# A change to a kernel

A Trainium2 kernel in Tile. Each change is traced through the code before it is run; then its result is given, and at the end why.

## The inputs

From the reference program:

~~~python
kernel_name = 'mk_adaln_ffn_d1_seqx_r2_033c92'
~~~

The reference program's inputs, by name, type and shape:

~~~text
x: float32 [32, 128, 2048]
condB_codebook: float32 [32]
L0_cond_weight: float32 [2048, 2048]
L0_cond_scale_log: float32 [2048, 16, 1]
L0_cond_lora_A: float32 [64, 2048]
L0_cond_lora_B: float32 [2048, 64]
L0_ffn_W_base: float32 [2048, 2048]
L0_ffn_b_base: float32 [2048]
L0_ffn_A_w: float32 [16, 2048]
L0_ffn_B_w: float32 [2048, 16]
L0_ffn_router_w: float32 [8, 2048]
L0_ffn_cores: float32 [8, 16, 16]
~~~

## The kernel

This version passes the check below.

~~~python
from contextlib import ExitStack
import concourse.bass as bass
import concourse.tile as tile
from concourse import mybir
from concourse.bass import ts
from concourse.masks import make_identity
from concourse._compat import with_exitstack
F32 = mybir.dt.float32
BF16 = mybir.dt.bfloat16
U16 = mybir.dt.uint16
I32 = mybir.dt.int32
AF = mybir.ActivationFunctionType
ALU = mybir.AluOpType
AX = mybir.AxisListType
PSUM = bass.MemoryType.PSUM
DRAM = bass.MemoryType.DRAM
P = 128
BIG = 3.0e38
LORA_SCALE = 32.0 / 64.0
MIX_SCALE = 32.0 / 16.0
def quantizer_tables(nc, work, const, psum, cb):
    K = cb.shape[1]
    T = K - 1
    levels = K.bit_length() - 1
    assert K == 1 << levels
    top = work.tile([P, 1], F32, name="top")
    nc.vector.tensor_reduce(top, cb, AX.X, ALU.max, apply_absolute_value=True)
    nc.vector.tensor_scalar(top, top, 1e-8, None, ALU.max)
    rtop = work.tile([P, 1], F32, name="rtop")
    nc.vector.reciprocal(rtop, top)
    nc.vector.tensor_scalar(cb, cb, rtop, None, ALU.mult)
    t = work.tile([P, T], F32, name="t")
    nc.vector.tensor_tensor(t, cb[:, 0:T], cb[:, 1:K], ALU.add)
    nc.vector.tensor_scalar(t, t, 0.5, None, ALU.mult)
    lo = work.tile([P, 1], F32, name="lo0")
    hi = work.tile([P, 1], F32, name="hi0")
    nc.vector.memset(lo, -BIG)
    nc.vector.memset(hi, BIG)
    for d in range(levels):
        n = 1 << d
        first, apart = (K >> (d + 1)) - 1, K >> d
        node = t[:, first : first + (n - 1) * apart + 1 : apart]
        lo2 = work.tile([P, n, 2], F32, name=f"lo{d + 1}")
        hi2 = work.tile([P, n, 2], F32, name=f"hi{d + 1}")
        nc.vector.tensor_copy(lo2[:, :, 0], lo)
        nc.vector.tensor_tensor(lo2[:, :, 1], lo, node, ALU.max)
        nc.vector.tensor_tensor(hi2[:, :, 0], hi, node, ALU.min)
        nc.vector.tensor_copy(hi2[:, :, 1], hi)
        lo, hi = (a.rearrange("p n c -> p (n c)") for a in (lo2, hi2))
    before = work.tile([P, T, T], F32, name="before")
    nc.gpsimd.memset(before, 0.0)
    for m in range(1, T):
        nc.gpsimd.memset(before[:, m, 0:m], 1.0)
    place = work.tile([P, T], F32, name="place")
    nc.vector.tensor_reduce(place, before, AX.X, ALU.add)
    def inner(a, n):
        return a.unsqueeze(1).to_broadcast([P, n, a.shape[1]])
    def outer(a, n):
        return a.unsqueeze(2).to_broadcast([P, a.shape[1], n])
    less = work.tile([P, T, T], F32, name="less")
    nc.vector.tensor_tensor(less, inner(t, T), outer(t, T), ALU.is_equal)
    nc.vector.tensor_tensor(before, before, less, ALU.mult)
    nc.vector.tensor_tensor(less, inner(t, T), outer(t, T), ALU.is_lt)
    nc.vector.tensor_tensor(less, less, before, ALU.add)
    rank = work.tile([P, T], F32, name="rank")
    nc.vector.tensor_reduce(rank, less, AX.X, ALU.add)
    nc.vector.tensor_tensor(less, inner(rank, T), outer(place, T), ALU.is_equal)
    nc.vector.tensor_tensor(less, less, inner(t, T), ALU.mult)
    tsort = work.tile([P, T], F32, name="tsort")
    nc.vector.tensor_reduce(tsort, less, AX.X, ALU.add)
    leaf = work.tile([P, T, K], F32, name="leaf")
    below = work.tile([P, T, K], F32, name="below")
    nc.vector.tensor_tensor(leaf, outer(tsort, K), inner(lo, T), ALU.is_ge)
    nc.vector.tensor_tensor(below, outer(tsort, K), inner(hi, T), ALU.is_lt)
    nc.vector.tensor_tensor(leaf, leaf, below, ALU.mult)
    nc.vector.tensor_tensor(leaf, leaf, inner(cb, T), ALU.mult)
    step = psum.tile([P, T], F32, name="step")
    nc.vector.tensor_reduce(step, leaf, AX.X, ALU.add)
    neg_t = const.tile([P, T], F32, name="neg_t")
    nc.vector.tensor_scalar(neg_t, tsort, -1.0, 0.0, ALU.mult, ALU.add)
    return neg_t, step
def exp_exact(nc, work, out, x):
    shape = list(x.shape)
    v = nc.vector
    v.tensor_scalar(x, x, -87.0, 88.0, ALU.max, ALU.min)
    k = work.tile(shape, F32, name="exp_k")
    half = 1.5 * 2.0**23
    v.tensor_scalar(k, x, 1.44269504088896341, half, ALU.mult, ALU.add)
    v.tensor_scalar(k, k, half, None, ALU.subtract)
    r = work.tile(shape, F32, name="exp_r")
    v.scalar_tensor_tensor(r, k, -0.693359375, x, ALU.mult, ALU.add)
    v.scalar_tensor_tensor(r, k, 2.12194440e-4, r, ALU.mult, ALU.add)
    y = work.tile(shape, F32, name="exp_y")
    v.tensor_scalar(y, r, 1.9875691500e-4, None, ALU.mult)
    for c in (1.3981999507e-3, 8.3334519073e-3, 4.1665795894e-2, 1.6666665459e-1, 5.0000001201e-1):
        v.scalar_tensor_tensor(y, y, c, r, ALU.add, ALU.mult)
    v.tensor_tensor(y, y, r, ALU.mult)
    v.tensor_tensor(y, y, r, ALU.add)
    bits = work.tile(shape, I32, name="exp_bits")
    v.tensor_scalar(bits, k, 127.0, float(1 << 23), ALU.add, ALU.mult)
    v.scalar_tensor_tensor(out, y, 1.0, bits.bitcast(F32), ALU.add, ALU.mult)
@with_exitstack
def adaln_ffn_kernel(
    ctx: ExitStack,
    tc: tile.TileContext,
    xT: bass.AP,
    codebook: bass.AP,
    weight: bass.AP,
    scale_log: bass.AP,
    lora_A: bass.AP,
    lora_B: bass.AP,
    lora_BT: bass.AP,
    wbT: bass.AP,
    bias: bass.AP,
    raT: bass.AP,
    bwT: bass.AP,
    cores: bass.AP,
    outT: bass.AP,
):
    nc = tc.nc
    D, N = xT.shape
    NS, _, NM, _ = weight.shape
    NQ = wbT.shape[0]
    OQ = wbT.shape[3]
    O = NQ * OQ
    NOB = O // P
    NI = D // P
    R = lora_A.shape[0]
    NRA = raT.shape[2]
    Q = bwT.shape[0]
    E = NRA - Q
    K = codebook.shape[0]
    T = K - 1
    TB = 512
    NTB = N // TB
    NSUB = TB // P
    F = NM * P
    const = ctx.enter_context(tc.tile_pool(name="const", bufs=1))
    big = ctx.enter_context(tc.tile_pool(name="big", bufs=NQ))
    dram = ctx.enter_context(tc.tile_pool(name="dram", bufs=1, space=DRAM))
    rac = const.tile([P, NS, NRA], F32, name="rac")
    wc_dram = [dram.tile([P, NS, OQ], F32, name=f"wc_dram{oq}") for oq in range(NQ)]
    with ExitStack() as sa:
        sa.enter_context(tc.manual_schedule())
        psum_t = sa.enter_context(tc.tile_pool(name="psum_t", bufs=1, space=PSUM))
        psum_d = sa.enter_context(tc.tile_pool(name="psum_d", bufs=1, space=PSUM))
        psum_m = sa.enter_context(tc.tile_pool(name="psum_m", bufs=3, space=PSUM))
        ca = sa.enter_context(tc.tile_pool(name="ca", bufs=1))
        scale = ca.tile([P, NS, NM], F32, name="scale")
        rscale = ca.tile([P, NS, NM], F32, name="rscale")
        wpool = sa.enter_context(tc.tile_pool(name="wpool", bufs=2))
        lora_BT_sb = ca.tile([R, NM, P], F32, name="lora_BT_sb")
        strips = {}
        def load(s):
            w = wpool.tile([P, NM, P], F32, tag="w", name=f"w_{s}")
            nc.sync.dma_start(w, weight[s])
            la = wpool.tile([R, P], F32, tag="la", name=f"la_{s}", bufs=3)
            nc.sync.dma_start(la, lora_A[:, ts(s, P)])
            strips[s] = {"w": w, "la": la}
        with tc.tile_pool(name="tables", bufs=1) as tables:
            log = tables.tile([P, NS * NM], F32, name="log")
            nc.scalar.dma_start(log, scale_log.rearrange("p s m -> p (s m)"))
            nc.scalar.dma_start(lora_BT_sb, lora_BT.rearrange("r (m p) -> r m p", p=P))
            cb = const.tile([P, K], F32, name="cb")
            nc.sync.dma_start(cb, codebook.partition_broadcast(P))
            load(0)
            load(1)
            exp_exact(nc, tables, scale.rearrange("p s m -> p (s m)"), log)
            nc.vector.reciprocal(rscale, scale)
            neg_t, step = quantizer_tables(nc, tables, const, psum_t, cb)
        apool = sa.enter_context(tc.tile_pool(name="apool", bufs=3))
        mpool = sa.enter_context(tc.tile_pool(name="mpool", bufs=2))
        spool = sa.enter_context(tc.tile_pool(name="spool", bufs=2))
        lora_B_sb = ca.tile([P, NM, R], F32, name="lora_B_sb")
        nc.sync.dma_start(lora_B_sb, lora_B.rearrange("(m p) r -> p m r", p=P))
        ra_sb = ca.tile([P, NM, NRA], F32, name="ra_sb")
        nc.sync.dma_start(ra_sb, raT)
        wb = []
        for oq in range(NQ):
            b = big.tile([P, NM, OQ], F32, tag="big", name=f"wb_{oq}")
            for h in range(2):
                m = ts(h, NM // 2)
                (nc.sync if h == 0 else nc.scalar).dma_start(b[:, m, :], wbT[oq][:, m, :])
            wb.append(b)
        def delta(s):
            d = psum_d.tile([P, NM, P], F32, tag="d", name=f"d_{s}")
            for m in range(NM):
                nc.tensor.matmul(
                    d[:, m, :], lora_BT_sb[:, m, :], strips[s]["la"], start=True, stop=True
                )
            strips[s]["d"] = d
        def normalize(s):
            w = strips[s]["w"]
            a = apool.tile([P, NM, P], F32, tag="a", name=f"a_{s}")
            nc.gpsimd.tensor_copy(a.rearrange("p m i -> p (m i)"), cb[:, 0:1].to_broadcast([P, F]))
            strips[s]["a"] = a
            nc.vector.scalar_tensor_tensor(
                w, strips[s]["d"], LORA_SCALE, w, ALU.mult, ALU.add
            )
            nc.gpsimd.tensor_tensor(
                w, w, rscale[:, s, :].unsqueeze(2).to_broadcast([P, NM, P]), ALU.mult
            )
        def quantize(s, at):
            q = strips[s]["w"].rearrange("p m i -> p (m i)")
            a = strips[s]["a"].rearrange("p m i -> p (m i)")
            for r in range(T):
                above = mpool.tile([P, F], BF16, tag="above", name=f"above_{s}_{r}")
                nc.scalar.activation(above, q, AF.Relu, bias=neg_t[:, r : r + 1])
                nc.vector.copy_predicated(
                    a, above.bitcast(U16), step[:, r : r + 1].to_broadcast([P, F])
                )
                for do in at.get(r, []):
                    do()
        def straight_through(s):
            w, a = strips[s]["w"], strips[s]["a"]
            nc.gpsimd.tensor_tensor(a, a, w, ALU.subtract)
            nc.gpsimd.tensor_tensor(a, a, w, ALU.add)
            nc.gpsimd.tensor_tensor(
                a, a, scale[:, s, :].unsqueeze(2).to_broadcast([P, NM, P]), ALU.mult
            )
        lora_c = ca.tile([R, O + NRA], F32, name="lora_c")
        def columns(oq):
            return slice(oq * OQ, (oq + 1) * OQ) if oq < NQ else slice(O, O + NRA)
        def rhs(oq, m):
            return wb[oq][:, m, :] if oq < NQ else ra_sb[:, m, :]
        def lora_columns(oq):
            c = columns(oq)
            n = c.stop - c.start
            ps = psum_m.tile([P, OQ], F32, tag="m", name=f"lc_{oq}")
            for m in range(NM):
                nc.tensor.matmul(
                    ps[:R, :n], lora_B_sb[:, m, :], rhs(oq, m), start=(m == 0), stop=(m == NM - 1)
                )
            nc.scalar.mul(lora_c[:, c], ps[:R, :n], LORA_SCALE)
        def multiply(s, oq):
            c = columns(oq)
            n = c.stop - c.start
            ps = psum_m.tile([P, OQ], F32, tag="m", name=f"m_{s}_{oq}")
            for m in range(NM):
                nc.tensor.matmul(
                    ps[:, :n], strips[s]["a"][:, m, :], rhs(oq, m), start=(m == 0), stop=False
                )
            nc.tensor.matmul(ps[:, :n], strips[s]["la"], lora_c[:, c], start=False, stop=True)
            strips[s][oq] = ps
        def keep(s, oq):
            ps = strips[s][oq]
            if oq == NQ:
                nc.scalar.copy(rac[:, s, :], ps[:, :NRA])
                return
            out = spool.tile([P, OQ], F32, tag="out", name=f"out_{s}_{oq}")
            nc.scalar.copy(out, ps)
            nc.sync.dma_start(wc_dram[oq][:, s, :], out)
        order = [NQ] + list(range(NQ))
        delta(0)
        normalize(0)
        for s in range(NS):
            at = {}
            def behind(r, f, *args):
                at.setdefault(r, []).append(lambda: f(*args))
            if s + 1 < NS:
                if s > 0:
                    load(s + 1)
                delta(s + 1)
                behind(14, normalize, s + 1)
            if s > 0:
                for k, oq in enumerate(order):
                    behind(6 * k, multiply, s - 1, oq)
                    if k < NQ:
                        behind(min(6 * k + 13, T - 1), keep, s - 1, oq)
                if s > 1:
                    behind(6, keep, s - 2, order[NQ])
            elif s == 0:
                for k in range(NQ + 1):
                    behind(26 + k, lora_columns, k)
            quantize(s, at)
            straight_through(s)
        keep(NS - 2, order[NQ])
        for oq in order:
            multiply(NS - 1, oq)
            keep(NS - 1, oq)
    xpool = ctx.enter_context(tc.tile_pool(name="xpool", bufs=2))
    cbp = ctx.enter_context(tc.tile_pool(name="cbp", bufs=1))
    sp = ctx.enter_context(tc.tile_pool(name="sp", bufs=1))
    op = ctx.enter_context(tc.tile_pool(name="op", bufs=3))
    ps_o = ctx.enter_context(tc.tile_pool(name="ps_o", bufs=4, space=PSUM))
    ps_r = ctx.enter_context(tc.tile_pool(name="ps_r", bufs=1, space=PSUM))
    xTr = xT.rearrange("(c p) t -> p c t", p=P)
    blocks = {}
    def load_x(tb):
        xt = xpool.tile([P, NI, TB], F32, tag="x", name=f"x_{tb}")
        for h in range(4):
            c = ts(h, NI // 4)
            nc.sync.dma_start(xt[:, c, :], xTr[:, c, ts(tb, TB)])
        blocks[tb] = {"x": xt}
    ident = cbp.tile([P, P], F32, name="ident")
    make_identity(nc, ident)
    bias_sb = cbp.tile([P, NOB], F32, name="bias_sb")
    cores_sb = cbp.tile([P, NQ, P // NQ], F32, name="cores_sb")
    nc.gpsimd.memset(cores_sb, 0.0)
    for oq in range(NQ):
        nc.scalar.dma_start(cores_sb[:, oq, 0:Q], cores)
    nc.scalar.dma_start(bias_sb, bias)
    load_x(0)
    wc = []
    for oq in range(NQ):
        b = big.tile([P, NS, OQ], F32, tag="big", name=f"wc_{oq}")
        for h in range(2):
            c = ts(h, OQ // 2)
            nc.scalar.dma_start(b[:, :, c], wc_dram[oq][:, :, c])
        wc.append(b)
    G = P // NQ
    bw_sb = cbp.tile([P, OQ], F32, name="bw_sb")
    for oq in range(NQ):
        nc.scalar.dma_start(bw_sb[oq * G : oq * G + Q, :], bwT[:, ts(oq, OQ)])
    def route(tb):
        xt = blocks[tb]["x"]
        ps = ps_r.tile([P, NSUB, NRA], F32, tag="ra", name=f"ra_{tb}")
        for j in range(NSUB):
            for i in range(NI):
                nc.tensor.matmul(
                    ps[:, j, :], xt[:, i, ts(j, P)], rac[:, i, :], start=(i == 0), stop=(i == NI - 1)
                )
        ra = sp.tile([P, NSUB, NRA], F32, tag="ra_sb", name=f"ra_sb_{tb}")
        nc.vector.tensor_copy(ra, ps)
        logits = ra[:, :, Q:NRA]
        stat = sp.tile([P, NSUB], F32, tag="stat", name=f"stat_{tb}")
        nc.vector.tensor_reduce(stat, logits, AX.X, ALU.max)
        e = sp.tile([P, NSUB, E], F32, tag="e", name=f"e_{tb}")
        nc.vector.tensor_tensor(
            e, logits, stat.unsqueeze(2).to_broadcast([P, NSUB, E]), ALU.subtract
        )
        nc.scalar.activation(e, e, AF.Exp)
        total = sp.tile([P, NSUB], F32, tag="total", name=f"total_{tb}")
        nc.vector.tensor_reduce(total, e, AX.X, ALU.add)
        nc.vector.reciprocal(total, total)
        nc.vector.tensor_tensor(e, e, total.unsqueeze(2).to_broadcast([P, NSUB, E]), ALU.mult)
        z = sp.tile([P, NSUB, E, Q], F32, tag="z", name=f"z_{tb}")
        for j in range(NSUB):
            nc.vector.tensor_tensor(
                z[:, j],
                e[:, j, :].unsqueeze(2).to_broadcast([P, E, Q]),
                ra[:, j, 0:Q].unsqueeze(1).to_broadcast([P, E, Q]),
                ALU.mult,
            )
        blocks[tb]["z"] = z
    def mix_transpose(tb):
        z = blocks[tb]["z"]
        zt_ps = ps_r.tile([P, TB], F32, tag="zt", name=f"zt_ps_{tb}")
        for j in range(NSUB):
            nc.tensor.transpose(zt_ps[:, ts(j, P)], z[:, j].rearrange("p e r -> p (e r)"), ident)
        zt = z.rearrange("p j e r -> p (j e r)")
        nc.vector.tensor_copy(zt, zt_ps)
        blocks[tb]["zt"] = zt
    def mix(tb):
        mx_ps = ps_r.tile([P, TB], F32, tag="mx", name=f"mx_ps_{tb}")
        nc.tensor.matmul(
            mx_ps, cores_sb.rearrange("p g q -> p (g q)"), blocks[tb]["zt"], start=True, stop=True
        )
        mx = sp.tile([P, TB], F32, tag="mx_sb", name=f"mx_{tb}")
        nc.scalar.mul(mx, mx_ps, MIX_SCALE)
        blocks[tb]["mx"] = mx
    def output(tb, ob):
        xt = blocks[tb]["x"]
        oq, c = ob * P // OQ, ts(ob % (OQ // P), P)
        ps = ps_o.tile([P, TB], F32, tag="o", name=f"o_{tb}_{ob}")
        for i in range(NI):
            nc.tensor.matmul(ps, wc[oq][:, i, c], xt[:, i, :], start=(i == 0), stop=False)
            if ob == 0 and i == NI // 2:
                mix(tb)
        g = slice(oq * G, oq * G + Q)
        nc.tensor.matmul(ps, bw_sb[g, c], blocks[tb]["mx"][g, :], start=False, stop=True)
        o = op.tile([P, TB], F32, tag="o_sb", name=f"o_sb_{tb}_{ob}")
        nc.vector.scalar_tensor_tensor(
            o, ps, bias_sb[:, ob : ob + 1], xt[:, ob, :], ALU.add, ALU.add
        )
        nc.sync.dma_start(outT[ts(ob, P), ts(tb, TB)], o)
    route(0)
    for tb in range(NTB):
        mix_transpose(tb)
        if tb + 1 < NTB:
            load_x(tb + 1)
        for ob in range(NOB):
            if tb + 1 < NTB and ob == NOB - 2:
                route(tb + 1)
            output(tb, ob)
def _layouts(
    x, condB_codebook, L0_cond_weight, L0_cond_scale_log, L0_cond_lora_A, L0_cond_lora_B,
    L0_ffn_W_base, L0_ffn_b_base, L0_ffn_A_w, L0_ffn_B_w, L0_ffn_router_w, L0_ffn_cores,
):
    import numpy as np
    a = {k: np.asarray(v) for k, v in locals().items() if k != "np"}
    O, D = a["L0_cond_weight"].shape
    nm, ns, oq = O // P, D // P, 512
    ra = np.concatenate([a["L0_ffn_A_w"], a["L0_ffn_router_w"]], axis=0)
    return {
        "xT": a["x"].reshape(-1, D).T,
        "codebook": a["condB_codebook"],
        "weight": a["L0_cond_weight"].reshape(nm, P, ns, P).transpose(2, 1, 0, 3),
        "scale_log": a["L0_cond_scale_log"].reshape(nm, P, ns).transpose(1, 2, 0),
        "lora_A": a["L0_cond_lora_A"],
        "lora_B": a["L0_cond_lora_B"],
        "lora_BT": a["L0_cond_lora_B"].T,
        "wbT": a["L0_ffn_W_base"].T.reshape(nm, P, -1, oq).transpose(2, 1, 0, 3),
        "bias": a["L0_ffn_b_base"].reshape(-1, P).T,
        "raT": ra.T.reshape(nm, P, -1).transpose(1, 0, 2),
        "bwT": a["L0_ffn_B_w"].T,
        "cores": a["L0_ffn_cores"].reshape(-1, a["L0_ffn_cores"].shape[2]),
    }
def kernel(**inputs):
    import numpy as np
    import concourse.bacc as bacc
    from concourse.bass_utils import run_bass_kernel_spmd
    shape = np.asarray(inputs["x"]).shape
    nc = bacc.Bacc("TRN2", target_bir_lowering=False, num_devices=1)
    arrays, args = {}, []
    for name, v in _layouts(**inputs).items():
        v = np.ascontiguousarray(v)
        arrays[f"in_{name}"] = v
        args.append(
            nc.dram_tensor(f"in_{name}", v.shape, mybir.dt.from_np(v.dtype), kind="ExternalInput").ap()
        )
    n, d = shape[0] * shape[1], shape[2]
    args.append(nc.dram_tensor("outT", (d, n), F32, kind="ExternalOutput").ap())
    with tile.TileContext(nc) as tc:
        adaln_ffn_kernel(tc, *args)
    r = run_bass_kernel_spmd(nc, [arrays], core_ids=[0])
    return np.ascontiguousarray(r.results[0]["outT"].T).reshape(shape)
~~~

## The check

Each version is built for the chip and then run in the instruction-level simulator with its race detector on. The run must end, and the outputs must be finite and agree with the reference within bounds. A version can fail by a data race, a semaphore race, a deadlock, NaN or inf, wrong values, a read of memory that it has not written, or a refusal by the build. The simulator fills memory that was never written with NaN and refuses most reads of bytes that still belong to an earlier tile. Tile gives a tile its slot at its first write; tiles of one tag take their slots in the order in which the code first writes them, while other ready work may be reordered; a deadlock over slots is found when the kernel is built. The race detector takes semaphore waits and drains, with what follows from them, as order. Queue order serves between TensorE's matmuls and transposes, except in the row-tile case below; on another engine it does not order a compute instruction's write after an earlier compute instruction's read, whatever the distance. It also counts as data races, when nothing orders them, two engines on one PSUM bank and 32-partition quadrant, reads included; two matmuls from different row tiles of one tiling mode into one bank and quadrant; and two Pool instructions in which different Q7 cores both read or both write the same 16 partitions, the cores being counted from each operand's start partition. A wait on an engine's compute instruction covers its earlier compute instructions. Most reads of SBUF or PSUM bytes last written under another tensor's name are refused, padding included.

## Change 1, to the kernel above

~~~diff
--- before.py
+++ after.py
@@ -131,17 +131,21 @@
     E = NRA - Q
     K = codebook.shape[0]
     T = K - 1
-    TB = 512
-    NTB = N // TB
-    NSUB = TB // P
     F = NM * P
+    RP = 32
+    TG = 1024
+    HT = TG // 2
+    QT = TG // 4
+    NG = N // TG
+    NSUB = TG // P
     const = ctx.enter_context(tc.tile_pool(name="const", bufs=1))
-    big = ctx.enter_context(tc.tile_pool(name="big", bufs=NQ))
     dram = ctx.enter_context(tc.tile_pool(name="dram", bufs=1, space=DRAM))
-    rac = const.tile([P, NS, NRA], F32, name="rac")
+    rac = const.tile([P, NS, RP], F32, name="rac")
+    nc.gpsimd.memset(rac, 0.0)
     wc_dram = [dram.tile([P, NS, OQ], F32, name=f"wc_dram{oq}") for oq in range(NQ)]
     with ExitStack() as sa:
         sa.enter_context(tc.manual_schedule())
+        big = sa.enter_context(tc.tile_pool(name="big", bufs=NQ))
         psum_t = sa.enter_context(tc.tile_pool(name="psum_t", bufs=1, space=PSUM))
         psum_d = sa.enter_context(tc.tile_pool(name="psum_d", bufs=1, space=PSUM))
         psum_m = sa.enter_context(tc.tile_pool(name="psum_m", bufs=3, space=PSUM))
@@ -245,7 +249,7 @@
         def keep(s, oq):
             ps = strips[s][oq]
             if oq == NQ:
-                nc.scalar.copy(rac[:, s, :], ps[:, :NRA])
+                nc.scalar.copy(rac[:, s, 0:NRA], ps[:, :NRA])
                 return
             out = spool.tile([P, OQ], F32, tag="out", name=f"out_{s}_{oq}")
             nc.scalar.copy(out, ps)
@@ -278,63 +282,231 @@
         for oq in order:
             multiply(NS - 1, oq)
             keep(NS - 1, oq)
-    xpool = ctx.enter_context(tc.tile_pool(name="xpool", bufs=2))
+    OUTER = [1, 5, 6, 2, 3, 7, 4]
+    INNER = [1, 6, 2, 5, 7, 3, 4]
+    slot = {m: i for i, m in enumerate(OUTER)}
+    SPARE = len(OUTER)
+    NK = NS // 4
+    HB = NK * 2
+    s_dram = dram.tile([7, 7, P, NK, OQ], F32, name="s_dram")
+    with ExitStack() as sc:
+        sc.enter_context(tc.manual_schedule())
+        yp = sc.enter_context(tc.tile_pool(name="yp", bufs=1))
+        zp = sc.enter_context(tc.tile_pool(name="zp", bufs=1))
+        queues = [nc.sync, nc.scalar]
+        for g in range(NK):
+            y = yp.tile([P, 8, 2, 2, OQ], F32, tag="y", name=f"y_{g}")
+            for n, (k, ph, ih) in enumerate(
+                [(slot[4], 1, 1), (SPARE, 1, 0), (slot[1], 0, 0), (slot[2], 0, 1)]
+            ):
+                for b in range(2):
+                    s = (2 * ih + b) * NK + g
+                    for a in range(2):
+                        queues[(a + b) % 2].dma_start(y[:, k, b, a, :], wc_dram[2 * ph + a][:, s, :])
+            flat = y.rearrange("p k b a o -> p k (b a o)")
+            def w(m):
+                return flat[:, SPARE if m == 0 else slot[m], :]
+            nc.vector.tensor_tensor(w(5), w(0), w(4), ALU.add)
+            nc.vector.tensor_tensor(w(6), w(5), w(1), ALU.subtract)
+            nc.gpsimd.tensor_tensor(w(7), w(1), w(0), ALU.subtract)
+            nc.vector.tensor_tensor(w(3), w(2), w(6), ALU.subtract)
+            w11, w21, w12, w22 = (y[:, 0:7, b, a, :] for b in range(2) for a in range(2))
+            z = {m: zp.tile([P, 7, OQ], F32, tag=f"z{m}", name=f"z{m}_{g}") for m in (5, 6, 7, 3)}
+            nc.vector.tensor_tensor(z[5], w21, w22, ALU.add)
+            nc.vector.tensor_tensor(z[6], z[5], w11, ALU.subtract)
+            nc.gpsimd.tensor_tensor(z[7], w11, w21, ALU.subtract)
+            nc.vector.tensor_tensor(z[3], w12, z[6], ALU.subtract)
+            z |= {1: w11, 2: w12, 4: w22}
+            for n, m in enumerate((1, 2, 4, 5, 6, 3, 7)):
+                for k in range(7):
+                    queues[(n + k) % 2].dma_start(s_dram[k, m - 1, :, g, :], z[m][:, k, :])
+    ctx.enter_context(tc.manual_schedule())
     cbp = ctx.enter_context(tc.tile_pool(name="cbp", bufs=1))
-    sp = ctx.enter_context(tc.tile_pool(name="sp", bufs=1))
-    op = ctx.enter_context(tc.tile_pool(name="op", bufs=3))
-    ps_o = ctx.enter_context(tc.tile_pool(name="ps_o", bufs=4, space=PSUM))
-    ps_r = ctx.enter_context(tc.tile_pool(name="ps_r", bufs=1, space=PSUM))
-    xTr = xT.rearrange("(c p) t -> p c t", p=P)
-    blocks = {}
-    def load_x(tb):
-        xt = xpool.tile([P, NI, TB], F32, tag="x", name=f"x_{tb}")
-        for h in range(4):
-            c = ts(h, NI // 4)
-            nc.sync.dma_start(xt[:, c, :], xTr[:, c, ts(tb, TB)])
-        blocks[tb] = {"x": xt}
+    xp = ctx.enter_context(tc.tile_pool(name="xp", bufs=1))
+    tp = ctx.enter_context(tc.tile_pool(name="tp", bufs=1))
+    stp = ctx.enter_context(tc.tile_pool(name="stp", bufs=3))
+    mp = ctx.enter_context(tc.tile_pool(name="mp", bufs=1))
+    up = ctx.enter_context(tc.tile_pool(name="up", bufs=1))
+    cp = ctx.enter_context(tc.tile_pool(name="cp", bufs=3))
+    xrp = ctx.enter_context(tc.tile_pool(name="xrp", bufs=2))
+    rp = ctx.enter_context(tc.tile_pool(name="rp", bufs=1))
+    ps_z = ctx.enter_context(tc.tile_pool(name="ps_z", bufs=3, space=PSUM))
+    ps_m = ctx.enter_context(tc.tile_pool(name="ps_m", bufs=2, space=PSUM))
     ident = cbp.tile([P, P], F32, name="ident")
     make_identity(nc, ident)
-    bias_sb = cbp.tile([P, NOB], F32, name="bias_sb")
-    cores_sb = cbp.tile([P, NQ, P // NQ], F32, name="cores_sb")
+    ones = cbp.tile([P, 1], F32, name="ones")
+    nc.vector.tensor_reduce(ones, ident[:, Q : P : RP], AX.X, ALU.add)
+    stack = cbp.tile([P, RP], F32, name="stack")
+    nc.vector.tensor_reduce(stack, ident.rearrange("p (j c) -> p c j", c=RP), AX.X, ALU.add)
+    cores_sb = cbp.tile([P, 4, RP], F32, name="cores_sb")
     nc.gpsimd.memset(cores_sb, 0.0)
-    for oq in range(NQ):
-        nc.scalar.dma_start(cores_sb[:, oq, 0:Q], cores)
-    nc.scalar.dma_start(bias_sb, bias)
-    load_x(0)
-    wc = []
-    for oq in range(NQ):
-        b = big.tile([P, NS, OQ], F32, tag="big", name=f"wc_{oq}")
+    bw_sb = cbp.tile([P, NOB // 4, P], F32, name="bw_sb")
+    for j in range(4):
+        nc.scalar.dma_start(cores_sb[:, j, 0:Q], cores)
+        for rows, what in ((slice(RP * j, RP * j + Q), bwT), (slice(RP * j + Q, RP * j + Q + 1), bias)):
+            nc.scalar.dma_start(bw_sb[rows], what.rearrange("q (n j p) -> q j n p", j=4, p=P)[:, j])
+    xTr = xT.rearrange("(c p) t -> p c t", p=P)
+    outr = outT.rearrange("(c p) t -> p c t", p=P)
+    state = {}
+    live = {}
+    def load_x(tag, g, ih, th):
+        x = xp.tile([P, HB, HT], F32, tag=tag, name=f"{tag}_{g}_{ih}{th}")
         for h in range(2):
-            c = ts(h, OQ // 2)
-            nc.scalar.dma_start(b[:, :, c], wc_dram[oq][:, :, c])
-        wc.append(b)
-    G = P // NQ
-    bw_sb = cbp.tile([P, OQ], F32, name="bw_sb")
-    for oq in range(NQ):
-        nc.scalar.dma_start(bw_sb[oq * G : oq * G + Q, :], bwT[:, ts(oq, OQ)])
-    def route(tb):
-        xt = blocks[tb]["x"]
-        ps = ps_r.tile([P, NSUB, NRA], F32, tag="ra", name=f"ra_{tb}")
+            c = ts(h, HB // 2)
+            nc.sync.dma_start(x[:, c], xTr[:, ts(2 * ih + h, HB // 2), ts(2 * g + th, HT)])
+        live[tag] = x
+    def load_s(n):
+        k, m = OUTER[n // 7 % 7], INNER[n % 7]
+        s = stp.tile([P, NK, OQ], F32, tag="s", name=f"s_{n}")
+        nc.sync.dma_start(s, s_dram[slot[k], m - 1])
+        state["s", n] = s
+    def blk(x, a, b):
+        return x[:, a * NK : (a + 1) * NK, b * QT : (b + 1) * QT]
+    def outer(out, in0, in1, piece):
+        c = ts(piece, HB // 4)
+        nc.vector.tensor_tensor(live[out][:, c], live[in0][:, c], live[in1][:, c], ALU.subtract)
+    OPERAND = {1: "xA", 5: "xB", 6: "xC", 2: "xA", 3: "xB", 7: "xA", 4: "xC"}
+    def inner(n, t):
+        x = live[OPERAND[OUTER[n % 7]]]
+        out = tp.tile([P, NK, QT], F32, tag=f"t{t}", name=f"t{t}_{n}")
+        state["t", n, t] = out
+        in0, in1 = {
+            1: lambda: (blk(x, 0, 1), blk(x, 0, 0)),
+            2: lambda: (blk(x, 1, 1), state["t", n, 1]),
+            3: lambda: (blk(x, 1, 1), blk(x, 0, 1)),
+            4: lambda: (state["t", n, 2], blk(x, 1, 0)),
+        }[t]()
+        nc.vector.tensor_tensor(out, in0, in1, ALU.subtract)
+    def product(n):
+        o, m = n // 7, INNER[n % 7]
+        x = live[OPERAND[OUTER[o % 7]]]
+        rhs = {1: (0, 0), 2: (1, 0), 3: (1, 1)}.get(m)
+        rhs = blk(x, *rhs) if rhs else state["t", o, {4: 4, 5: 1, 6: 2, 7: 3}[m]]
+        s = state["s", n]
+        more = m in (2, 3)
+        key = {1: "a", 2: "a", 6: "b", 5: "c", 3: "c", 7: "d", 4: "e"}[m]
+        if not more:
+            state["z", o, key] = ps_z.tile([P, NK, QT], F32, tag="z", name=f"z_{n}")
+        z = state["z", o, key]
+        per = 512 // QT
+        for c in range(NK):
+            for k in range(NK):
+                nc.tensor.matmul(
+                    z[:, c, :],
+                    s[:, k, ts(c, P)],
+                    rhs[:, k, :],
+                    start=not more and k == 0 and c % per == 0,
+                    stop=k == NK - 1 and c % per == per - 1,
+                    skip_group_check=True,
+                )
+    def bufs(g):
+        return {t: state.get((t, g)) for t in ("M1", "M5", "U2", "C12")}
+    def new(t, g):
+        state[t, g] = mp.tile([P, HB, HT], F32, tag=t, name=f"{t}_{g}")
+        return state[t, g]
+    def temp(t, o):
+        state[t, o] = up.tile([P, NK, QT], F32, tag=t, name=f"{t}_{o}")
+        return state[t, o]
+    def block(g, o, a, b, ps, how):
+        kind = OUTER[o % 7]
+        add = ALU.subtract if kind == 4 else ALU.add
+        t = {1: "M1", 5: "M5", 6: "U2", 2: "M1", 3: "C12", 7: "U2", 4: "U2"}[kind]
+        dst = blk(state[t, g], a, b)
+        if kind in (1, 5):
+            nc.scalar.copy(dst, ps) if how is None else how(dst)
+        elif kind == 6:
+            m1 = blk(state["M1", g], a, b)
+            if how is None:
+                nc.vector.tensor_tensor(dst, ps, m1, ALU.add)
+            else:
+                how(dst)
+                nc.gpsimd.tensor_tensor(dst, dst, m1, ALU.add)
+        elif how is None:
+            nc.vector.tensor_tensor(dst, dst, ps, add)
+        else:
+            c = cp.tile([P, NK, QT], F32, tag="c", name=f"c_{o}_{a}{b}")
+            how(c)
+            nc.gpsimd.tensor_tensor(dst, dst, c, add)
+    def after(n):
+        o, m = n // 7, INNER[n % 7]
+        g = o // 7
+        z = {k: state.get(("z", o, k)) for k in "abcde"}
+        if m == 1:
+            if OUTER[o % 7] in (1, 5, 6):
+                new({1: "M1", 5: "M5", 6: "U2"}[OUTER[o % 7]], g)
+            nc.scalar.copy(temp("m1", o), z["a"])
+        elif m == 6:
+            nc.vector.tensor_tensor(temp("u2", o), z["b"], state["m1", o], ALU.add)
+        elif m == 2:
+            block(g, o, 0, 0, z["a"], None)
+        elif m == 5:
+            nc.scalar.copy(temp("m5", o), z["c"])
+        elif m == 7:
+            nc.vector.tensor_tensor(temp("u3", o), z["d"], state["u2", o], ALU.add)
+            block(
+                g, o, 1, 1, None,
+                lambda d: nc.gpsimd.tensor_tensor(d, state["u3", o], state["m5", o], ALU.add),
+            )
+        elif m == 3:
+            block(
+                g, o, 0, 1, None,
+                lambda d: nc.vector.tensor_tensor(d, z["c"], state["u2", o], ALU.add),
+            )
+        elif m == 4:
+            block(
+                g, o, 1, 0, None,
+                lambda d: nc.vector.tensor_tensor(d, state["u3", o], z["e"], ALU.subtract),
+            )
+    def join(t, g, parts):
+        u = state["U2", g]
+        m5 = state["M5", g]
+        out = new("C12", g) if t == "C12" else m5
+        for a in range(2):
+            for b in range(2):
+                nc.gpsimd.tensor_tensor(blk(out, a, b), blk(u, a, b), blk(m5, a, b), ALU.add)
+    def route(g, tag, ih, th):
+        if (ih, th) == (0, 0):
+            state["acc", g] = ps_m.tile([P, HT], F32, tag="m", name=f"acc_{g}")
+        acc = state["acc", g]
+        first, last = (ih == 0), (ih == 1)
+        for c in range(HB):
+            q = slice(RP * (2 * th + c % 2), RP * (2 * th + c % 2 + 1))
+            nc.tensor.matmul(
+                acc[q, :],
+                rac[:, HB * ih + c, :],
+                live[tag][:, c, :],
+                start=first and c < 2,
+                stop=last and c >= HB - 2,
+                tile_position=(0, q.start),
+                skip_group_check=True,
+            )
+    def route_out(g):
+        accs = rp.tile([P, HT], F32, tag="accs", name=f"accs_{g}")
+        nc.scalar.copy(accs, state["acc", g])
+        state["accs", g] = accs
+    def logits(g):
+        ps = ps_m.tile([P, NSUB, RP], F32, tag="m", name=f"ra_{g}")
         for j in range(NSUB):
-            for i in range(NI):
-                nc.tensor.matmul(
-                    ps[:, j, :], xt[:, i, ts(j, P)], rac[:, i, :], start=(i == 0), stop=(i == NI - 1)
-                )
-        ra = sp.tile([P, NSUB, NRA], F32, tag="ra_sb", name=f"ra_sb_{tb}")
-        nc.vector.tensor_copy(ra, ps)
-        logits = ra[:, :, Q:NRA]
-        stat = sp.tile([P, NSUB], F32, tag="stat", name=f"stat_{tb}")
-        nc.vector.tensor_reduce(stat, logits, AX.X, ALU.max)
-        e = sp.tile([P, NSUB, E], F32, tag="e", name=f"e_{tb}")
-        nc.vector.tensor_tensor(
-            e, logits, stat.unsqueeze(2).to_broadcast([P, NSUB, E]), ALU.subtract
-        )
+            h = slice(64 * (j // 4), 64 * (j // 4 + 1))
+            nc.tensor.matmul(
+                ps[:, j, :], state["accs", g][h, ts(j % 4, P)], stack[h, :], start=(j == 0), stop=(j == NSUB - 1),
+                skip_group_check=True,
+            )
+        state["ra", g] = ps
+    def softmax(g):
+        ra = rp.tile([P, NSUB, NRA], F32, tag="ra", name=f"ra_sb_{g}")
+        nc.vector.tensor_copy(ra, state["ra", g][:, :, 0:NRA])
+        lg = ra[:, :, Q:NRA]
+        stat = rp.tile([P, NSUB], F32, tag="stat", name=f"stat_{g}")
+        nc.vector.tensor_reduce(stat, lg, AX.X, ALU.max)
+        e = rp.tile([P, NSUB, E], F32, tag="e", name=f"e_{g}")
+        nc.vector.tensor_tensor(e, lg, stat.unsqueeze(2).to_broadcast([P, NSUB, E]), ALU.subtract)
         nc.scalar.activation(e, e, AF.Exp)
-        total = sp.tile([P, NSUB], F32, tag="total", name=f"total_{tb}")
+        total = rp.tile([P, NSUB], F32, tag="total", name=f"total_{g}")
         nc.vector.tensor_reduce(total, e, AX.X, ALU.add)
         nc.vector.reciprocal(total, total)
         nc.vector.tensor_tensor(e, e, total.unsqueeze(2).to_broadcast([P, NSUB, E]), ALU.mult)
-        z = sp.tile([P, NSUB, E, Q], F32, tag="z", name=f"z_{tb}")
+        z = rp.tile([P, NSUB, E, Q], F32, tag="zt", name=f"zt_{g}")
         for j in range(NSUB):
             nc.vector.tensor_tensor(
                 z[:, j],
@@ -342,47 +514,105 @@
                 ra[:, j, 0:Q].unsqueeze(1).to_broadcast([P, E, Q]),
                 ALU.mult,
             )
-        blocks[tb]["z"] = z
-    def mix_transpose(tb):
-        z = blocks[tb]["z"]
-        zt_ps = ps_r.tile([P, TB], F32, tag="zt", name=f"zt_ps_{tb}")
-        for j in range(NSUB):
-            nc.tensor.transpose(zt_ps[:, ts(j, P)], z[:, j].rearrange("p e r -> p (e r)"), ident)
-        zt = z.rearrange("p j e r -> p (j e r)")
-        nc.vector.tensor_copy(zt, zt_ps)
-        blocks[tb]["zt"] = zt
-    def mix(tb):
-        mx_ps = ps_r.tile([P, TB], F32, tag="mx", name=f"mx_ps_{tb}")
-        nc.tensor.matmul(
-            mx_ps, cores_sb.rearrange("p g q -> p (g q)"), blocks[tb]["zt"], start=True, stop=True
+        state["zt", g] = z.rearrange("p j e r -> p j (e r)")
+    def flip(g, h):
+        z = state["zt", g]
+        ps = ps_m.tile([P, HT], F32, tag="m", name=f"zt_ps_{g}_{h}")
+        for j in range(4):
+            nc.tensor.transpose(ps[:, ts(j, P)], z[:, 4 * h + j, :], ident)
+        nc.scalar.copy(z[:, 4 * h : 4 * h + 4, :].rearrange("p j c -> p (j c)"), ps)
+    def mix(g, h):
+        if h == 0:
+            state["mx", g] = rp.tile([P, TG], F32, tag="mx", name=f"mx_{g}")
+        ps = ps_m.tile([P, HT], F32, tag="m", name=f"mx_ps_{g}_{h}")
+        zt = state["zt", g][:, 4 * h : 4 * h + 4, :].rearrange("p j c -> p (j c)")
+        nc.tensor.matmul(ps, cores_sb.rearrange("p g q -> p (g q)"), zt, start=True, stop=True)
+        nc.scalar.activation(
+            state["mx", g][:, ts(h, HT)], ps, AF.Identity, bias=ones, scale=MIX_SCALE
         )
-        mx = sp.tile([P, TB], F32, tag="mx_sb", name=f"mx_{tb}")
-        nc.scalar.mul(mx, mx_ps, MIX_SCALE)
-        blocks[tb]["mx"] = mx
-    def output(tb, ob):
-        xt = blocks[tb]["x"]
-        oq, c = ob * P // OQ, ts(ob % (OQ // P), P)
-        ps = ps_o.tile([P, TB], F32, tag="o", name=f"o_{tb}_{ob}")
-        for i in range(NI):
-            nc.tensor.matmul(ps, wc[oq][:, i, c], xt[:, i, :], start=(i == 0), stop=False)
-            if ob == 0 and i == NI // 2:
-                mix(tb)
-        g = slice(oq * G, oq * G + Q)
-        nc.tensor.matmul(ps, bw_sb[g, c], blocks[tb]["mx"][g, :], start=False, stop=True)
-        o = op.tile([P, TB], F32, tag="o_sb", name=f"o_sb_{tb}_{ob}")
-        nc.vector.scalar_tensor_tensor(
-            o, ps, bias_sb[:, ob : ob + 1], xt[:, ob, :], ALU.add, ALU.add
-        )
-        nc.sync.dma_start(outT[ts(ob, P), ts(tb, TB)], o)
-    route(0)
-    for tb in range(NTB):
-        mix_transpose(tb)
-        if tb + 1 < NTB:
-            load_x(tb + 1)
-        for ob in range(NOB):
-            if tb + 1 < NTB and ob == NOB - 2:
-                route(tb + 1)
-            output(tb, ob)
+    def rest(t, g, ph, th, pair):
+        out = state[t, g]
+        c = slice(2 * pair, 2 * pair + 2)
+        for d in range(2):
+            ob = HB * ph + 2 * pair + d
+            j = ob % 4
+            ps = ps_m.tile([P, HT], F32, tag="m", name=f"r_{t}_{g}_{pair}{d}")
+            nc.tensor.matmul(
+                ps,
+                bw_sb[RP * j : RP * j + Q + 1, ob // 4, :],
+                state["mx", g][RP * j : RP * j + Q + 1, ts(th, HT)],
+                start=True,
+                stop=True,
+            )
+            state["r", d] = ps
+        for d in range(2):
+            o = out[:, 2 * pair + d, :]
+            nc.vector.tensor_tensor(o, o, state["r", d], ALU.add)
+        nc.gpsimd.tensor_tensor(out[:, c], out[:, c], state["xr", t, pair], ALU.add)
+    def load_r(t, g, ph, th, pair):
+        xr = xrp.tile([P, 2, HT], F32, tag="xr", name=f"xr_{t}_{g}_{pair}")
+        nc.sync.dma_start(xr, xTr[:, HB * ph + 2 * pair : HB * ph + 2 * pair + 2, ts(2 * g + th, HT)])
+        state["xr", t, pair] = xr
+    def store(t, g, ph, th, pair):
+        c = HB * ph + 2 * pair
+        nc.sync.dma_start(outr[:, c : c + 2, ts(2 * g + th, HT)], state[t, g][:, 2 * pair : 2 * pair + 2])
+    early, late = {}, {}
+    def at(where, n, f, *args):
+        where.setdefault(n, []).append((f, args))
+    at(early, 0, lambda g: (route(g, "xA", 0, 0), route(g, "xB", 0, 1)))
+    at(early, 1, lambda g: load_x("xC", g, 1, 1))
+    at(early, 4, lambda g: route(g, "xC", 1, 1))
+    at(early, 8, lambda g: load_x("xA", g, 1, 0))
+    at(early, 11, lambda g: route(g, "xA", 1, 0))
+    at(early, 15, lambda g: load_x("xB", g, 1, 1))
+    at(early, 29, lambda g: load_x("xA", g, 0, 1))
+    at(early, 43, lambda g: g + 1 < NG and (load_x("xA", g + 1, 0, 0), load_x("xB", g + 1, 0, 1)))
+    for i in range(4):
+        at(late, 1 + i, lambda g, i: outer("xB", "xB", "xA", i), i)
+        at(late, 8 + i, lambda g, i: outer("xC", "xC", "xB", i), i)
+        at(late, 22 + i, lambda g, i: outer("xC", "xC", "xA", i), i)
+        at(late, 30 + i, lambda g, i: outer("xA", "xB", "xA", i), i)
+    at(late, 11, route_out)
+    at(late, 12, logits)
+    at(late, 12, softmax)
+    at(late, 15, lambda g: (flip(g, 0), flip(g, 1)))
+    at(late, 17, lambda g: (mix(g, 0), mix(g, 1)))
+    at(late, 21, lambda g: join("C12", g, None))
+    at(late, 42, lambda g: join("C22", g, None))
+    for t, n, ph, th in (("M1", 28, 0, 0), ("C12", 35, 0, 1), ("M5", 43, 1, 1), ("U2", 49, 1, 0)):
+        for pair in range(4):
+            at(late, n + pair - 1, lambda g, *a: load_r(a[0], g, *a[1:]), t, ph, th, pair)
+            at(late, n + pair, lambda g, *a: rest(a[0], g, *a[1:]), t, ph, th, pair)
+            at(late, n + pair + 2, lambda g, *a: store(a[0], g, *a[1:]), t, ph, th, pair)
+    NP = 49
+    total = NP * NG
+    load_x("xA", 0, 0, 0)
+    load_x("xB", 0, 0, 1)
+    for n in range(3):
+        load_s(n)
+    for t in (1, 2):
+        inner(0, t)
+    def do(where, n):
+        for g in range(NG):
+            for f, args in where.get(n - NP * g, []):
+                f(g, *args)
+    for n in range(total + 8):
+        do(early, n)
+        o, j = n // 7, n % 7
+        if n < total:
+            product(n)
+        do(late, n)
+        if o < total // 7:
+            if j == 0:
+                inner(o, 3)
+            if j == 2:
+                inner(o, 4)
+            if j in (5, 6) and o + 1 < total // 7:
+                inner(o + 1, j - 4)
+        if n + 3 < total and n < total:
+            load_s(n + 3)
+        if 1 <= n <= total:
+            after(n - 1)
 def _layouts(
     x, condB_codebook, L0_cond_weight, L0_cond_scale_log, L0_cond_lora_A, L0_cond_lora_B,
     L0_ffn_W_base, L0_ffn_b_base, L0_ffn_A_w, L0_ffn_B_w, L0_ffn_router_w, L0_ffn_cores,
@@ -401,7 +631,7 @@
         "lora_B": a["L0_cond_lora_B"],
         "lora_BT": a["L0_cond_lora_B"].T,
         "wbT": a["L0_ffn_W_base"].T.reshape(nm, P, -1, oq).transpose(2, 1, 0, 3),
-        "bias": a["L0_ffn_b_base"].reshape(-1, P).T,
+        "bias": a["L0_ffn_b_base"].reshape(1, -1),
         "raT": ra.T.reshape(nm, P, -1).transpose(1, 0, 2),
         "bwT": a["L0_ffn_B_w"].T,
         "cores": a["L0_ffn_cores"].reshape(-1, a["L0_ffn_cores"].shape[2]),
~~~

### Trace

1. The diff, in order.
 - Constants: `RP = 32`, `TG = 1024`, `HT = 512`, `QT = 256`. `big` moves into `sa`; `rac` becomes `[P, NS, 32]` with a memset.
 - `keep` writes only `rac[:, s, 0:NRA]`.
 - New phase `sc`: tiles `y`, `z5/6/7/3`, and DRAM tensor `s_dram`.
 - Third phase: new SBUF pools, PSUM pools `ps_z` (3) and `ps_m` (2), new `ones`, `stack`, `cores_sb`, `bw_sb`.
 - New helpers: `load_x`, `load_s`, `outer`, `inner`, `product`, `after`, `join`, `route`, `logits`, `softmax`, `flip`, `mix`, `rest`, `store`.
 - New schedule tables `early` and `late`. `bias` is laid out as `(1, O)`.

2. Shapes. `s[:, k, ts(c, P)]` for c below NK, with OQ = 512, fits NK = 4, so NS = 16 and HB = 8. `wc_dram[2 * ph + a]` uses NQ = 4. `z` in PSUM is 4*256*4 = 4 KiB, two banks; three buffers give 6 banks and `ps_m` adds 2, total 8. That fits.

3. SBUF bytes in the last phase.
 - x 49152, t 16384, s 24576, mp 65536, up 16384, cp 12288, xr 8192: 192512.
 - rp with Q = 16 and E = 8: 2048+768+32+256+32+4096+4096 = 11328.
 - cbp: 512+32+128+512+2048 = 3232.
 - const: rac 2048 plus two small tables of about 256 in all.
 - Total about 209376, against about 208 KiB. It fits for these sizes.

4. Phase `sc`. Slots are 1:0, 5:1, 6:2, 2:3, 3:4, 7:5, 4:6, spare 7. The DMAs write 6, 7, 0, 3; the four subtractions and additions write 1, 2, 5, 4. So `y[:, 0:7, ...]` is fully written before the inner combinations. The sums are the Winograd ones (w21+w22, minus w11, and so on). Each `s_dram[k, m-1]` gets g = 0..3 before `load_s`. Closed by those lines.

5. `rac` padding and the bias row. Columns NRA..31 come from the memset under the same name. `ones` is 1 where p % 32 == Q, the PSUM value there is 0 because `cores_sb` columns past Q are 0, and row Q of each `bw_sb` block holds bias. `rest` reads only rows `RP*j : RP*j+Q+1`, all written.

6. `product` accumulation. With `per = 2`, start is set at c = 0 and c = 2, k = 0. Column block c = 1 finds clear bits and overwrites, as the Trainium skill's PSUM page describes for disjoint columns. m = 2 adds onto key "a" after `m1` was copied at the previous trip, and m = 3 adds onto "c" after `m5`. Slots for a, b, c, d, e: b is read at j = 2 and the last read of a is `after` at j = 3, so one slot is free for d at j = 4 and another for e at j = 6. No cycle there.

7. X buffers. xB is rewritten at late 1..4 and its inner differences begin at n = 5; xC at 8..11 before n = 12; xA is reloaded at 8 after its last product at 6; xC at 22..25 after its product at 20; xA at 30..33 before `inner(5, 1)` at 33. All are in order.

8. `route`. Column tiles at 0, 32, 64, 96 use all 128 rows, so there is one row group. th = 0 writes quadrants 0 and 1; th = 1 writes 2 and 3. Start covers c = 0 and 1 of ih = 0, one clear per quadrant. Different column tiles write disjoint quadrants, which is sound.

9. `logits`, at late 12. `ps = ps_m.tile([P, NSUB, RP], ...)` is 8*32*4 = 1 KiB, one bank. The matmul is `ps[:, j, :], state["accs", g][h, ts(j % 4, P)], stack[h, :]` with `h = slice(64 * (j // 4), 64 * (j // 4 + 1))`. For j = 0..3 both operands start at partition 0 with K = 64; for j = 4..7 they start at partition 64 with K = 64. Does anything order j = 3 and j = 4?
 - The outputs have 128 partitions, so all four quadrants of that bank are written by both.
 - The operands' start partition gives the row tile, so j = 3 is row tile 0 and j = 4 is row tile 64, of the same 64-row mode.
 - Both are TensorE instructions issued back to back. No reader, wait or drain lies between them; the first reader of `ps` is the `tensor_copy` in `softmax`, after j = 7.
 - Queue order holds between TensorE instructions except across row tiles of one tiling mode that write one bank and quadrant. The Trainium skill's PSUM page says that different row tiles may not write the same bank at the same time and that software must synchronise them.
 The pair is unordered on every schedule.

10. `rest` also uses row tiles (32*j, 17 rows), but d = 0 and d = 1 are separate tiles in separate banks if both are live; reuse of a slot follows the vector read. If NG exceeds 1, `acc` of the next group holds one `ps_m` slot at n = 49..60; d = 1 then needs d = 0's slot, released by a vector add that does not depend on d = 1. How manual scheduling treats that is not printed, so no verdict rests on it.

11. `join("C12", g, None)` at late 21 reads all four blocks of U2. Block (1,0) of o = 2 is written in `after(20)`, and the loop calls `do(late, 21)` before `after(n - 1)` in the trip n = 21. U2 was made in `after(14)`, and blocks (0,0), (1,1), (0,1) by `after(16)`, `after(18)`, `after(19)`. So for g = 0 the gpsimd add reads block (1,0) unwritten under that name. At late 42 the C22 join likewise misses the last part of U3. This is a second fault, also certain.

12. Ranking. The row-tile conflict in `logits` belongs to trip 12 of the schedule; the unwritten read of U2 belongs to trip 21, after many further products on TensorE. Both are certain, and neither needs the build to refuse. The forecast is that the race detector stops on the two row tiles in one bank first, with the unwritten U2 read as the main alternative.

Verdict before the run: it fails with a data race (chance of passing: 3 in 100).

### Result

The version failed with a data race.

~~~text
PsumBankConflict: PSUM bank conflict (core 0): PE WRITE(ra_0_4648) and the earlier PE WRITE(ra_0_4648) both use PSUM bank 7, partitions 0-31, and nothing orders them: the earlier instruction is PE instruction #1940 and engine PE is only synchronized with PE instructions through #1904. PSUM collision: two Tensor Engine matmuls from different row tiles (stationary operands at SBUF partitions 0 and 64, tiling mode 64x128) write the same PSUM bank quadrant (partitions 0-127 and 0-127) without ordering. The PE array runs different row tiles of one tiling mode concurrently; on trn2 this is NRT error 1004 (PSUM_COLLISION) at 4 or more fp32 columns per matmul and silently wrong sums at 1-2 columns.
Prior Instruction I-4652 :  PE Matmult out=[dt.float32@ra_0_4648_set+96:[[256, 128], [1, 32]]] in=[dt.float32@stack_4292_set:[[32, 64], [1, 32]], dt.float32@accs_0_4626_set+384:[[512, 64], [1, 128]]] start_tensor_calc=False stop_tensor_calc=False tile_size=(64, 128) tile_position=(0, 0) 
Current Instruction I-4653 :  PE Matmult out=[dt.float32@ra_0_4648_set+128:[[256, 128], [1, 32]]] in=[dt.float32@stack_4292_set+2048:[[32, 64], [1, 32]], dt.float32@accs_0_4626_set+32768:[[512, 64], [1, 128]]] start_tensor_calc=False stop_tensor_calc=False tile_size=(64, 128) tile_position=(64, 0) 
~~~

## Trying a fix

Step 9 found this: `ra_0_4648` in bank 7, j = 3 at stationary partition 0 and j = 4 at partition 64, unordered. Each 64-row half needs its own bank; `ps_m` has two slots free there. Step 11's early joins must also follow `after(20)` and `after(41)`.

~~~diff
--- before.py
+++ after.py
@@ -486,15 +486,17 @@
         state["accs", g] = accs
     def logits(g):
-        ps = ps_m.tile([P, NSUB, RP], F32, tag="m", name=f"ra_{g}")
-        for j in range(NSUB):
-            h = slice(64 * (j // 4), 64 * (j // 4 + 1))
-            nc.tensor.matmul(
-                ps[:, j, :], state["accs", g][h, ts(j % 4, P)], stack[h, :], start=(j == 0), stop=(j == NSUB - 1),
-                skip_group_check=True,
-            )
-        state["ra", g] = ps
+        for th in range(2):
+            ps = ps_m.tile([P, 4, RP], F32, tag="m", name=f"ra_{g}_{th}")
+            h = slice(64 * th, 64 * (th + 1))
+            for j in range(4):
+                nc.tensor.matmul(
+                    ps[:, j, :], state["accs", g][h, ts(j, P)], stack[h, :], start=(j == 0), stop=(j == 3),
+                    skip_group_check=True,
+                )
+            state["ra", g, th] = ps
     def softmax(g):
         ra = rp.tile([P, NSUB, NRA], F32, tag="ra", name=f"ra_sb_{g}")
-        nc.vector.tensor_copy(ra, state["ra", g][:, :, 0:NRA])
+        for th in range(2):
+            nc.vector.tensor_copy(ra[:, 4 * th : 4 * th + 4, :], state["ra", g, th][:, :, 0:NRA])
         lg = ra[:, :, Q:NRA]
         stat = rp.tile([P, NSUB], F32, tag="stat", name=f"stat_{g}")
@@ -578,6 +580,6 @@
     at(late, 15, lambda g: (flip(g, 0), flip(g, 1)))
     at(late, 17, lambda g: (mix(g, 0), mix(g, 1)))
-    at(late, 21, lambda g: join("C12", g, None))
-    at(late, 42, lambda g: join("C22", g, None))
+    at(late, 22, lambda g: join("C12", g, None))
+    at(late, 43, lambda g: join("C22", g, None))
     for t, n, ph, th in (("M1", 28, 0, 0), ("C12", 35, 0, 1), ("M5", 43, 1, 1), ("U2", 49, 1, 0)):
         for pair in range(4):
~~~

Each bank now sees one row tile, and reuse of a slot waits for its reader. `acc` is copied at late 11, so both `ps_m` slots can serve; no space is added. The joins at 22 and 43 follow their last U2 block, precede the next change of U2, and the second still precedes `rest` of M5. Remaining risks are an untested later trip, slot pressure in `rest`, and the numerical bounds. Chance of passing: 79 in 100.

The patched version passed the check.

The run confirms that the patched version builds, ends without a race or an unwritten read, and agrees with the reference; it was not run on a chip. The patch cures both faults: each 64-row half of `logits` has its own bank, and both joins read finished blocks of U2. It gives up a free `ps_m` slot while both halves are live. Banks of their own are one way and not the only one: a wait between the two halves would also have ordered their writes to one bank. The join hunk was not run alone, so the run proves neither move separately.

## Why change 1 failed

The deciding rule is in the check's text and in the Trainium skill's PSUM page: TensorE queue order does not serve across row tiles of one tiling mode that write one bank and quadrant. The old `route` used 128 rows per matmul, so it had no second row tile.

Step 11's fault has its own rule: a join must stand after the `after` call that writes the last block it reads. The old kernel had no joins.

A chip would be harmed: the skill page gives error 1004 at 4 or more fp32 columns, and these have 32.

The trace in hindsight. Step 9 decided it, down to the pair j = 3 and j = 4.

Recounted: 192512 + 11328 + 3232 + 2304 = 209376 bytes in step 3, and the eight banks in step 2. The build finished, so space is settled.

Step 11's second fault is real by the code, though no run showed it: `do(late, 21)` precedes `after(20)`, which writes U2 block (1,0). The patched version lacks it: the joins stand at 22 and 43, after `after(20)` and `after(41)`.

Step 10's doubt rested on scheduling not printed; the patched version keeps that `rest` pattern at the same trips and passes. That settles it, since NG exceeds 1: N is 32 * 128 = 4096, so NG = 4.

To carry over. When a change slices the contraction rows of matmuls that share one PSUM tile, list the start partition of each operand: different row tiles of one tiling mode that write one bank and quadrant need a wait or drain that orders them, however far apart they stand on the TensorE queue, or else banks of their own.
